# A change to a kernel

A Trainium2 kernel in raw Bass. Each change is traced through the code before it is run; then its result is given, and at the end why.

## The inputs

The reference program's inputs, by name, type and shape:

~~~text
L0_attn_x: float32 [32, 256, 128]
L0_attn_qkv_w: float32 [128, 384]
L0_attn_qkv_b: float32 [384]
L0_attn_rq_w: float32 [128, 32]
L0_attn_rq_b: float32 [32]
L0_attn_rkv_w: float32 [128, 64]
L0_attn_rkv_b: float32 [64]
L0_attn_rout_w: float32 [32, 128]
L0_attn_rout_b: float32 [128]
L0_attn_out_w: float32 [128, 128]
L0_attn_out_b: float32 [128]
L0_attn_gl_w: float32 [8, 1]
L0_attn_gr_w: float32 [8, 1]
L0_ffn_weight: float32 [128, 128]
L0_ffn_ln_gamma: float32 [128]
L0_ffn_ln_beta: float32 [128]
L1_attn_W_qkv: float32 [128, 384]
L1_attn_b_qkv: float32 [384]
L1_attn_W_out: float32 [128, 128]
L1_attn_b_out: float32 [128]
L1_attn_w_sur: float32 [128]
L1_attn_b_sur: float32 []
L1_attn_threshold: float32 []
L1_ffn_w1_w: float32 [512, 128]
L1_ffn_w1_s: float32 [512]
L1_ffn_w2_w: float32 [512, 128]
L1_ffn_w2_s: float32 [512]
L1_ffn_h1_w: float32 [512, 512]
L1_ffn_h1_s: float32 [512]
L1_ffn_h2_w: float32 [512, 512]
L1_ffn_h2_s: float32 [512]
L1_ffn_w3_w: float32 [128, 512]
L1_ffn_w3_s: float32 [128]
~~~

## The kernel

This version passes the check below. Parts that the changes do not touch are left out, as marked.

~~~python
from contextlib import ExitStack
import numpy as np
import concourse.bass as bass
from concourse import mybir
F32 = mybir.dt.float32
BF16 = mybir.dt.bfloat16
I32 = mybir.dt.int32
ALU = mybir.AluOpType
ACT = mybir.ActivationFunctionType
AX_X = mybir.AxisListType.X
P = 128
NB, T, D = 32, 256, 128
BLK = T // P
H, HD = 16, 8
HP = H // 2
NLAT, LH, LD = 64, 4, 32
POOL = T // NLAT
HID = 512
HC = HID // P
BANK = 512
# ... lines 21 to 29 left out
SCOLS = H * T + H * P
UNIT = 2 * BANK
UNITS = SCOLS // UNIT
def shape_constants():
    bf = np.dtype("bfloat16")
# ... lines 35 to 38 left out
    own = (k < q)
    first = own | ((q == 0) & (k == 0))
# ... lines 41 to 49 stand in the diff
        chunk = (b * P + q) // POOL
# ... lines 51 to 57 stand in the diff
        sel[MLO + h, h, :] = 1
    for p in range(LH // 2):
# ... lines 60 to 71 left out
class Sequence:
    def __init__(self, t, lag):
        self.t, self.lag = t, lag
    def index(self):
        return self.t - self.lag
class Signal:
    def __init__(self, sem, per=1, step=1, start=0):
        self.sem, self.per, self.step, self.start = sem, per, step, start
    def at(self, s, n=None):
        n = self.per if n is None else n
        each = self.per * self.step
        return s.t * each + (n * self.step + self.start - s.lag * each)
# ... lines 84 to 97 stand in the diff
    def use(self, run, name):
        before = 0
# ... lines 100 to 107 left out
        self.ap, self.full, self.free, self.count = buffer.ap, buffer.full, buffer.free, count
    def wait_free(self, pe):
        pe.wait_ge(self.free, self.count + 1)
    def wait_full(self, eng):
        eng.wait_ge(self.full, self.count + 1)
    def wait_drained(self, eng):
        eng.wait_ge(self.free, self.count + 2)
# ... lines 115 to 117 left out
def build(nc, A, out):
    ctx = ExitStack()
    with ctx:
        def sb(name, shape, dt=F32):
            return ctx.enter_context(nc.sbuf_tensor(name, list(shape), dt))
# ... lines 123 to 125 left out
        def sig(name, per=1, step=1, start=0):
            s = Signal(sem(name), per, step, start)
            if start:
# ... lines 129 to 137 stand in the diff
        w_rq, b_rq = sb("w_rq", [P, LD]), sb("b_rq", [LD, 1])
# ... lines 139 to 148 left out
        h1t, h2t = sb("h1t", [P, HC, HID]), sb("h2t", [P, HC, HID])
        s1, s2, g1, g2 = (sb(n, [P, HC]) for n in ("s1", "s2", "g1", "g2"))
# ... lines 151 to 154 left out
        zc, zs = sb("zc", [P, SCOLS]), sb("zs", [P, SCOLS])
# ... lines 156 to 172 left out
        xn, xf = sb("xn", [P, BLK, D]), sb("xf", [P, BLK, D])
# ... lines 174 to 190 left out
        local, lat = sb("local", [P, BLK, D]), sb("lat", [P, BLK, LD])
# ... lines 192 to 195 left out
        mixed, out_t = gr, sb("out_t", [P, T])
# ... lines 197 to 202 left out
        xn1_t = sb("xn1_t", [P, T])
# ... lines 204 to 208 left out
        emb = sb("emb", [P, BLK, 2 * D])
# ... lines 210 to 231 stand in the diff
            for k, ap in enumerate(aps):
                full, free = sem(f"{name}_full{k}"), sig(f"{name}_free{k}", start=1).sem
# ... lines 234 to 236 left out
        unit = ring("unit", [pu[:, 0, :], pu[:, 1, :]], UNIT_USES)
        misc = ring("misc", [pm[:, 0, :], pm[:, 1, :]], MISC_USES)
        avuse = ring("av", [pav[:, :]], AV_USES)
# ... lines 240 to 249 left out
        xn_ready, xres_ready, xf_ready = sig("xn_ready", start=1), sig("xres_ready", start=1), sig("xf_ready")
# ... lines 251 to 255 left out
        stacked = [sig("stacked0", 3, 16, start=1), sig("stacked1", 3, 16, start=1)]
# ... lines 257 to 261 left out
        var1, rstd1, xn1_ready, x1res_ready = sig("var1"), sig("rstd1"), sig("xn1_ready"), sig("x1res_ready")
        imp_ready, eimp_ready = sig("imp_ready"), sig("eimp_ready")
# ... lines 264 to 271 stand in the diff
        dve_link = {F: sig("dve_first", DVE_LINKS[F]), M: sig("dve_middle", DVE_LINKS[M]), L: sig("dve_last", DVE_LINKS[L]), E: sig("dve_end", DVE_LINKS[E])}
        act_link = {M: sig("act_middle", 2), L: sig("act_last", 1)}
        pool_link = {M: sig("pool_middle", 3)}
        class Links:
# ... lines 276 to 282 left out
                    after(self.eng)
# ... lines 284 to 290 stand in the diff
        def phases(eng, iteration):
            for phase in PHASES:
# ... lines 293 to 302 left out
        for name, dst in (("ident", ident), ("ident_bf", ident_bf), ("win0", win0), ("win1", win1), ("cau0", cau0),
                          ("cau1", cau1), ("winl", winl), ("winl_t", winl_t), ("sel", sel), ("lat_cols", lat_cols), ("lat_rows", lat_rows),
                          ("lat_ones", rv_st)):
# ... lines 306 to 322 left out
        for dst, name in ((s1, "L1_ffn_w1_s"), (s2, "L1_ffn_w2_s"), (g1, "L1_ffn_h1_s"), (g2, "L1_ffn_h2_s")):
            loads.append((dst[:], A[name + "_cols"]))
        x_seq = A["L0_attn_x"].rearrange("b (k p) d -> b p k d", p=P)
        out_seq = out.rearrange("b (k p) d -> b p k d", p=P)
        x_chunk = A["L0_attn_x"].rearrange("b t d -> (b t) d").rearrange("(c n p) d -> c p n d", p=P, n=PRE)
        @block.sync
        def _(sp):
# ... lines 330 to 337 left out
            def stack(layer, s, run):
# ... lines 339 to 350 left out
                if layer == 0 and run.middle is not None:
                    unit(run, f"exp{UNITS - 1}").wait_full(sp)
                    apart(sp)
                if layer == 1 and run.last is not None:
                    unit(run, f"cosh{UNITS - 1}").wait_full(sp)
                    apart(sp)
                half = P // 2
                for e in range(2):
                    sp.dma_start(q_st[layer][e * half:(e + 1) * half, :, e, :],
# ... lines 360 to 378 stand in the diff
            phases(sp, iteration)
            sp.wait_ge(out_done.sem, out_done.at(Sequence(NB - 1, 0)))
        @block.vector
        def _(dve):
# ... lines 383 to 483 left out
            def heads_reduced(u, n, blocks, op, negate):
                heads, width = (8, P) if n < 2 else (4, T)
                h = 8 * n if n < 2 else 4 * (n - 2)
                dst = blocks[0 if n < 2 else 1][:, h:h + heads]
                u.wait_full(dve)
                V.tensor_reduce(out=dst, in_=u.ap.rearrange("p (h k) -> p h k", k=width), axis=AX_X, op=op, negate=negate).then_inc(u.free, 1)
# ... lines 490 to 534 left out
            def gate_logits(m):
                dve.wait_ge(gsum_ready.sem, gsum_ready.at(m))
                V.tensor_reduce(out=glog[:], in_=gl[:].rearrange("p k (h d) -> p (k h) d", d=HD), axis=AX_X, op=ALU.add).then_inc(glog_ready.sem, 1)
            def gate_sigmoid(m):
                dve.wait_ge(gexp_ready.sem, gexp_ready.at(m))
                V.tensor_scalar(gate[:], gexp[:], 0.5, 0.5, ALU.mult, ALU.add).then_inc(gate_ready.sem, 1)
# ... lines 541 to 584 left out
            def spikes(l, link):
                dve.wait_ge(eimp_ready.sem, eimp_ready.at(l))
                link(V.tensor_scalar(eimp[:], eimp[:], 1.0, None, ALU.add))
                link(V.reciprocal(eimp[:], eimp[:]))
                V.tensor_scalar(spike[:], eimp[:], thresh[:], None, ALU.is_gt).then_inc(spike_ready.sem, 1)
# ... lines 590 to 603 left out
            def sum_cosh(l, n):
                c = slice(n * UNIT, (n + 1) * UNIT)
                dve.wait_ge(sqrt_done.sem, sqrt_done.at(l, n + 1))
                V.tensor_tensor(zc[:, c], zc[:, c], zs[:, c], ALU.add).then_inc(sum_done.sem, 1)
            def least_squares(l, link):
                dve.wait_ge(zln_ready.sem, zln_ready.at(l))
                z3 = zd[:].rearrange("p (k h) -> p k h", k=BLK)
                link(V.scalar_tensor_tensor(nmax[1][:], z3, -1.0, z3, ALU.mult, ALU.mult))
                link(V.tensor_copy(nmax2[1][:, :, 0:H], nmax[1][:]))
                V.tensor_tensor(nmax2[1][:, :, MLO:MLO + H], nmax[1][:], nmax2[1][:, :, 0:H], ALU.subtract).then_inc(nmax_ready[1].sem, 1)
            def shift(run, l, n):
                c = slice(n * UNIT, (n + 1) * UNIT)
                dve.wait_ge(sq_done[n % 2].sem, sq_done[n % 2].at(l, n // 2 + 1))
# ... lines 617 to 638 stand in the diff
                    if f and n == 3:
# ... lines 640 to 661 stand in the diff
                    if l:
# ... lines 663 to 667 left out
                if f:
                    split(0, f, link[F])
                if m:
# ... lines 671 to 712 stand in the diff
                for one in link.values():
                    one.end()
            phases(dve, iteration)
        @block.gpsimd
        def _(pool):
            G = nc.gpsimd
            RMAX, RADD = bass.bass_isa.ReduceOp.max, bass.bass_isa.ReduceOp.add
            pool.wait_ge(cols_ready, 1)
            G.partition_all_reduce(wall[:], wcol[:], P, RADD).then_inc(all_ready, 1)
# ... lines 722 to 750 left out
            def gate_products(run, link):
                misc(run, "rem").wait_drained(pool)
                G.tensor_tensor(d4(gr), d4(remote), bc(gate_r[:].unsqueeze(1), [P, BLK * H, HD]), ALU.mult)
                avuse(run, "avT0").wait_drained(pool)
                link(G.tensor_tensor(d4(gl), d4(local), bc(gate_l[:].unsqueeze(1), [P, BLK * H, HD]), ALU.mult))
                G.tensor_tensor(gl[:], gl[:], gr[:], ALU.add).then_inc(gsum_ready.sem, 1)
            def mix(m, link):
# ... lines 758 to 760 left out
                G.tensor_tensor(mixed[:], gr[:], remote[:], ALU.add).then_inc(mixed_ready.sem, 1)
            def square(l, n):
# ... lines 763 to 768 stand in the diff
                c = prob1[:, n * UNIT:(n + 1) * UNIT]
                t = c.rearrange("p (h q) -> p h q", q=T)[:, :, 0:P] if n < 4 else c.rearrange("p (h q) -> p h q", q=P)
# ... lines 771 to 778 stand in the diff
                if l:
                    if e:
# ... lines 781 to 790 stand in the diff
                if f:
                    if m:
                        misc(run, "y0").wait_drained(pool)
                    pool.wait_ge(x_in.sem, x_in.at(f))
                    G.tensor_tensor(xres[:], x[:], bc(b_out0[:].unsqueeze(1), [P, BLK, D]), ALU.add).then_inc(xres_ready.sem, 1)
# ... lines 796 to 808 left out
        def _(act):
            S = nc.scalar
            act.wait_ge(weights_ready, 1)
            LOG_EXP, GELU = "natural_log_exp_and_others", "gelu_and_others"
# ... lines 813 to 831 left out
            def copied(u, dst, src):
                u.wait_full(act)
                S.activation(dst, src, ACT.Copy).then_inc(u.free, 1)
# ... lines 835 to 845 left out
            def importance_exp(run, m):
                if run.last:
                    act.wait_ge(spike_ready.sem, spike_ready.at(run.last))
                act.wait_ge(imp_ready.sem, imp_ready.at(m))
                S.activation(eimp[:], imp[:], ACT.Exp, scale=-1.0).then_inc(eimp_ready.sem, 1)
            def norm_exps(m, link):
                act.wait_ge(mink_ready.sem, mink_ready.at(m))
                link(S.activation(lnw[:], mink[:], ACT.Ln))
                S.activation(rnom[:], lnw[:], ACT.Exp, scale=-0.5)
                link(S.activation(nom[:], lnw[:], ACT.Exp, scale=0.5))
                S.activation(epos[:], nom[:], ACT.Exp)
                S.activation(eneg[:], nom[:], ACT.Exp, scale=-1.0).then_inc(exps_ready.sem, 1)
            def operands1(run, m):
                u = misc(run, "embT")
                u.wait_full(act)
                if run.first:
                    act.wait_ge(parts_ready[0].sem, parts_ready[0].at(run.first))
                S.activation(qk_t[:], u.ap, ACT.Copy).then_inc(u.free, 1)
                u.wait_drained(act)
                hi_part(1, run.first, m)
            def silu(run, l, c):
# ... lines 867 to 890 stand in the diff
                S.activation(zd[:], zmin[:], ACT.Ln).then_inc(zln_ready.sem, 1)
            def log(l, n):
                c = slice(n * UNIT, (n + 1) * UNIT)
                act.wait_ge(sum_done.sem, sum_done.at(l, n + 1))
                S.activation(zs[:, c], zc[:, c], ACT.Ln).then_inc(ln_done.sem, 1)
            def square_log(l, n):
                c = slice(n * UNIT, (n + 1) * UNIT)
                act.wait_ge(ln_done.sem, ln_done.at(l, n + 1))
                S.activation(zs[:, c], zs[:, c], ACT.Square).then_inc(sq_done[1].sem, 1)
            def weights1(run, n):
                c = slice(n * UNIT, (n + 1) * UNIT)
# ... lines 902 to 918 stand in the diff
                    latent_weights(run)
# ... lines 920 to 978 stand in the diff
                    one.end()
            phases(act, iteration)
        @block.tensor
        def _(pe):
            PE = nc.tensor
            pe.wait_ge(weights_ready, 1)
            def scores_by_query(u, layer, n, masks):
# ... lines 986 to 989 left out
                for b in range(2):
                    bank = u.ap[:, b * BANK:(b + 1) * BANK]
                    for s in range(per):
# ... lines 993 to 999 stand in the diff
                for b in range(2):
# ... lines 1001 to 1005 left out
                    for s, hp in enumerate(pairs):
# ... lines 1007 to 1009 left out
                        if shifts:
                            products += [(u.ap[:, o + e * w:o + (e + 1) * w], sel[:, 2 * hp + e, :], m_t[layer][:, queries]) for e in range(2)]
# ... lines 1012 to 1020 stand in the diff
                    for g in range(4):
# ... lines 1022 to 1028 stand in the diff
                    for v in range(4):
                        last = PE.transpose(use_t.ap[:, k * BANK + v * P:k * BANK + (v + 1) * P], o_t[:, v, k * P:(k + 1) * P], ident[:])
                last.then_inc(use_t.full, 1)
            def transposed(u, srcs):
                u.wait_free(pe)
                for n, src in enumerate(srcs):
                    last = PE.transpose(u.ap[:, n * P:(n + 1) * P], src, ident[:])
                last.then_inc(u.full, 1)
            def maxima_t(u, layer, s):
                pe.wait_ge(nmax_ready[layer].sem, nmax_ready[layer].at(s))
                u.wait_free(pe)
                for k in range(BLK):
                    last = PE.transpose(u.ap.bitcast(BF16)[:, k * P:(k + 1) * P], nmax2[layer][:, k, :], ident_bf[:])
                last.then_inc(u.full, 1)
            def project0(run):
                u = misc(run, "qk")
                misc(run, "xT").wait_drained(pe)
                u.wait_free(pe)
                PE.matmul(u.ap[:, 0:T], w_qkv0[:, 0:D], xn_t[:], start=True, stop=True)
                PE.matmul(u.ap[:, T:2 * T], w_qkv0[:, D:2 * D], xn_t[:], start=True, stop=True).then_inc(u.full, 1)
# ... lines 1049 to 1061 left out
            def latent_scores(run, m):
# ... lines 1063 to 1067 left out
                PE.matmul(u.ap, ident_bf[:], winl[:], start=False, stop=True).then_inc(u.full, 1)
            def latent_scores_t(run):
                u = misc(run, "lexp")
                misc(run, "mT").wait_drained(pe)
                u.wait_free(pe)
# ... lines 1073 to 1079 stand in the diff
                misc(run, "lexp").wait_drained(pe)
                pe.wait_ge(rv_ready.sem, rv_ready.at(m))
                for p in range(LH // 2):
                    last = PE.matmul(u.ap[0:2 * LD, 0:T], rv_st[:, p, :], prob_l[:, p, :], start=(p == 0), stop=(p == LH // 2 - 1))
                last.then_inc(u.full, 1)
            def latent_tokens(run):
                misc(run, "lo").wait_drained(pe)
# ... lines 1087 to 1118 left out
            def project1(run, m):
                pe.wait_ge(xn1_ready.sem, xn1_ready.at(m))
                transposed(misc(run, "x1T"), [xn1[:, 0, :], xn1[:, 1, :]])
                misc(run, "x1T").wait_drained(pe)
                for k, name in enumerate(("qkv1a", "qkv1b")):
                    u = misc(run, name)
                    u.wait_free(pe)
                    PE.matmul(u.ap[:, 0:3 * D], xn1_t[:, k * P:(k + 1) * P], w_qkv1[:], start=True, stop=True).then_inc(u.full, 1)
            def feed1(run, c):
                u = misc(run, f"f1_{c}")
# ... lines 1129 to 1137 stand in the diff
                    o = 2 * a + c
                    for k in range(HC):
# ... lines 1140 to 1147 stand in the diff
                    c = slice(k * P, (k + 1) * P)
                    for n in range(HC):
                        last = PE.matmul(u.ap[:, c], hid3[:, n, c], w3t[:, n, :], start=(n == 0), stop=(n == HC - 1))
                last.then_inc(u.full, 1)
            def outputs_t(run):
                avuse(run, "avT1").wait_drained(pe)
                transposed(misc(run, "yT"), [y1[:, 0, :], y1[:, 1, :]])
            def output(run):
                misc(run, "yT").wait_drained(pe)
                u = misc(run, "y1")
                u.wait_free(pe)
                for k in range(BLK):
                    c = slice(k * P, (k + 1) * P)
# ... lines 1161 to 1199 stand in the diff
                    if m:
# ... lines 1201 to 1207 left out
                    if m and n == 5:
# ... lines 1209 to 1248 stand in the diff
       "L0_ffn_ln_beta", "L1_attn_W_qkv", "L1_attn_b_qkv", "L1_attn_W_out", "L1_attn_b_out", "L1_attn_w_sur", "L1_attn_b_sur",
# ... lines 1250 to 1269 left out
~~~

## The check

Each version is built for the chip and then run in the instruction-level simulator with its race detector on. The run must end, and the outputs must be finite and agree with the reference within bounds. A version can fail by a data race, a semaphore race, a deadlock, NaN or inf, wrong values, a read of memory that it has not written, or a refusal by the build. The simulator fills memory that was never written with NaN and refuses most reads of bytes that still belong to an earlier tile.

## Change 1, to the kernel above

~~~diff
--- before.py
+++ after.py
@@ -41,9 +41,9 @@
     prev = (k >= q) & (k >= 1)
     neg = lambda ok: np.where(ok, 0.0, -BIG)
     c["win0"] = np.tile(neg(first), (1, 4)).astype(bf)
-    c["win1"] = np.tile(np.concatenate([neg(prev), neg(own)], 1), (1, 2)).astype(bf)
+    c["win1"] = np.concatenate([neg(prev), neg(own)], 1).astype(bf)
     c["cau0"] = np.tile(-neg(k <= q), (1, 4)).astype(bf)
-    c["cau1"] = np.tile(np.concatenate([np.zeros((P, P)), -neg(k <= q)], 1), (1, 2)).astype(bf)
+    c["cau1"] = np.concatenate([np.zeros((P, P)), -neg(k <= q)], 1).astype(bf)
     lat = np.arange(NLAT)[None, :]
     blocks = []
     for b in range(BLK):
@@ -51,7 +51,7 @@
         blocks.append(np.tile(neg((lat < chunk) | ((chunk == 0) & (lat == 0))), (1, LH)))
     c["winl"] = np.concatenate(blocks, 1).astype(bf)
     ok = (np.arange(P)[:, None] % NLAT) < np.arange(T)[None, :] // POOL
-    c["winl_t"] = np.tile(neg(ok), (1, LH // 2)).astype(bf)
+    c["winl_t"] = neg(ok).astype(bf)
     sel = np.zeros((P, H + LH // 2, P), np.float32)
     for h in range(H):
         sel[h, h, :] = 1
@@ -84,14 +84,22 @@
 class Phase:
     def __init__(self, t0, trips, stages):
         self.t0, self.trips, self.stages = t0, trips, stages
-LAG = {"first": 0, "middle": 1, "last": 2, "end": 3}
-PHASES = [Phase(0, 1, ("first",)), Phase(1, 1, ("first", "middle")), Phase(2, 1, ("first", "middle", "last")),
-          Phase(3, NB - 3, ("first", "middle", "last", "end")),
-          Phase(NB, 1, ("middle", "last", "end")), Phase(NB + 1, 1, ("last", "end")), Phase(NB + 2, 1, ("end",))]
+LAG = {"first": 0, "middle": 1, "last": 2, "end": 3, "out": 4}
+def pipeline_phases():
+    deepest = max(LAG.values())
+    at_work = lambda t: tuple(n for n, lag in LAG.items() if 0 <= t - lag < NB)
+    single = lambda t: Phase(t, 1, at_work(t))
+    head, tail = range(deepest + 1), range(NB, NB + deepest)
+    return [single(t) for t in head] + [Phase(deepest + 1, NB - deepest - 1, tuple(LAG))] + [single(t) for t in tail]
+PHASES = pipeline_phases()
 class Run:
     def __init__(self, phase, t):
         self.phase, self.t = phase, t
-        self.first, self.middle, self.last, self.end = (Sequence(t, LAG[n]) if n in phase.stages else None for n in LAG)
+        self.first, self.middle, self.last, self.end, self.out = (Sequence(t, LAG[n]) if n in phase.stages else None for n in LAG)
+    def before(self):
+        if self.phase.trips > 1:
+            return Run(self.phase, self.t - 1)
+        return next(Run(p, self.t - 1) for p in PHASES if p.t0 <= self.t - 1 < p.t0 + p.trips)
 class Buffer:
     def __init__(self, ap, uses, full, free):
         self.ap, self.uses, self.full, self.free = ap, uses, full, free
@@ -129,9 +137,9 @@
                 ahead.append(s)
             return s
         ident, ident_bf = sb("ident", [P, P]), sb("ident_bf", [P, P], BF16)
-        win0, win1 = sb("win0", [P, BANK], BF16), sb("win1", [P, BANK], BF16)
-        cau0, cau1 = sb("cau0", [P, BANK], BF16), sb("cau1", [P, BANK], BF16)
-        winl, winl_t = sb("winl", [P, BANK], BF16), sb("winl_t", [P, BANK], BF16)
+        win0, win1 = sb("win0", [P, BANK], BF16), sb("win1", [P, T], BF16)
+        cau0, cau1 = sb("cau0", [P, BANK], BF16), sb("cau1", [P, T], BF16)
+        winl, winl_t = sb("winl", [P, BANK], BF16), sb("winl_t", [P, T], BF16)
         sel = sb("sel", [P, H + LH // 2, P], BF16)
         lat_cols, lat_rows = sb("lat_cols", [P, LH // 2, LD]), sb("lat_rows", [LD, LH])
         w_qkv0, b_qk0, b_v0 = sb("w_qkv0", [P, 3 * D]), sb("b_qk0", [P, 2]), sb("b_v0", [P, D])
@@ -210,22 +218,21 @@
         x1res, spike = sb("x1res", [P, BLK, D]), sb("spike", [P, BLK])
         zmin, zsq, zsr, zd = (sb(n, [P, BLK * H]) for n in ("zmin", "zsq", "zsr", "zd"))
         prob1 = zs
-        y1 = sb("y1", [P, BLK, D])
-        hid1, hid2 = sb("hid1", [P, HC, T]), sb("hid2", [P, HC, T])
-        hid3 = hid1
-        xffn, xout = sb("xffn", [P, BLK, D]), sb("xout", [P, BLK, D])
+        y1 = local
+        hid1, hid2, hid3 = (sb(n, [P, HC, T]) for n in ("hid1", "hid2", "hid3"))
+        xatt, xold = sb("xatt", [P, BLK, D]), sb("xold", [P, BLK, D])
         scr = nc.dram_tensor("scr", [2, 2, P, len(SLOTS), T], BF16, kind="Internal").ap()
         pu = ctx.enter_context(nc.psum_tensor("pu", [P, 2, UNIT], F32))
         pav = ctx.enter_context(nc.psum_tensor("pav", [P, 2 * BANK], F32))
         pm = ctx.enter_context(nc.psum_tensor("pm", [P, 2, BANK], F32))
-        F, M, L, E = "first", "middle", "last", "end"
+        F, M, L, E, O = "first", "middle", "last", "end", "out"
         UNIT_USES = ([(M, f"max{n}") for n in range(UNITS)] + [(L, f"min{n}") for n in range(UNITS)]
                      + [use for n in range(UNITS) for use in ((M, f"exp{n}"), (L, f"cosh{n}"))]
                      + [(L, f"sub{n}") for n in range(UNITS)])
-        MISC_USES = [(E, "yT"), (M, "lmax"), (E, "y1"), (M, "mT"), (F, "xT"), (F, "qk"), (M, "lexp"), (M, "lo"), (M, "loT"), (M, "latT"),
-                     (M, "rem"), (L, "f1_0"), (L, "f1_1"), (L, "f1_2"), (L, "f1_3"), (F, "rqkv"), (F, "v"), (L, "f2_0"), (L, "f2_1"),
-                     (M, "mixT"), (M, "y0"), (L, "f3_0"), (M, "x1T"), (M, "qkv1a"), (M, "qkv1b"), (L, "f3_1"), (L, "mT1"), (L, "yffn"),
-                     (M, "embT")]
+        MISC_USES = [(M, "lmax"), (M, "mT"), (F, "xT"), (E, "yT"), (F, "qk"), (E, "y1"), (M, "lexp"), (M, "lo"), (M, "loT"), (M, "latT"),
+                     (M, "rem"), (E, "f2_0"), (E, "f2_1"), (L, "f1_0"), (L, "f1_1"), (L, "f1_2"), (L, "f1_3"), (F, "rqkv"), (F, "v"),
+                     (M, "mixT"), (M, "y0"), (M, "x1T"), (M, "qkv1a"), (M, "qkv1b"), (L, "mT1"), (O, "yffn"),
+                     (E, "f3_0"), (M, "embT"), (E, "f3_1")]
         AV_USES = [(E, "av1"), (E, "avT1"), (M, "av0"), (M, "avT0")]
         def ring(name, aps, uses):
             buffers = []
@@ -264,8 +271,11 @@
         mink_ready, exps_ready, emb_ready = (sig(n) for n in ("mink_ready", "exps_ready", "emb_ready"))
         v1_ready, spike_ready = sig("v1_ready"), sig("spike_ready")
         zmin_ready, zsr_ready, zsum_ready, zln_ready = (sig(n) for n in ("zmin_ready", "zsr_ready", "zsum_ready", "zln_ready"))
-        squared, sqrt_done, sum_done, ln_done, exp1_done, masked1 = (
-            sig(n, UNITS) for n in ("squared", "sqrt_done", "sum_done", "ln_done", "exp1_done", "masked1"))
+        sqrt_done, sum_done, ln_done, exp1_done, masked1 = (
+            sig(n, UNITS) for n in ("sqrt_done", "sum_done", "ln_done", "exp1_done", "masked1"))
+        SQUARED_BY_POOL = (1, 4)
+        squared = [sig("squared_act", UNITS - len(SQUARED_BY_POOL)), sig("squared_pool", len(SQUARED_BY_POOL))]
+        hid2_ready, hid3_ready, xold_ready = sig("hid2_ready"), sig("hid3_ready"), sig("xold_ready")
         sq_done = [sig(f"sq_done{k}", UNITS // 2) for k in range(2)]
         sil_ready = sig("sil_ready", HC)
         out_done = sig("out_done", 1, 16, start=1)
@@ -284,7 +294,7 @@
             def end(self):
                 assert self.n == self.counter.per, (self.counter.sem, self.n)
         def links_of(eng, counters, run):
-            seqs = {F: run.first, M: run.middle, L: run.last, E: run.end}
+            seqs = {F: run.first, M: run.middle, L: run.last, E: run.end, O: run.out}
             return {n: Links(eng, c, seqs[n]) for n, c in counters.items() if seqs[n] is not None}
         def apart(eng):
             eng.sem_inc(passed, 1)
@@ -360,19 +370,19 @@
                                  scr[layer, 0].rearrange("(p e d) s t -> e (d s) p t", e=2, d=HD)[e]).then_inc(stacked[layer].sem, 16)
                 sp.dma_start(k_st[layer][:], scr[layer, 1].rearrange("(p r) s t -> (r s) p t", p=HP)).then_inc(stacked[layer].sem, 16)
             def iteration(run):
-                f, m, e = run.first, run.middle, run.end
+                f, m, o = run.first, run.middle, run.out
                 if f:
                     sp.wait_ge(xn_ready.sem, xn_ready.at(f, 0))
                     apart(sp)
                     sp.wait_ge(xres_ready.sem, xres_ready.at(f, 0))
                     apart(sp)
                     sp.dma_start(x[:], x_seq[bass.ds(f.index(), 1)].rearrange("o p k d -> p (o k) d")).then_inc(x_in.sem, 16)
-                if e:
-                    misc(run, "y1").wait_drained(sp)
-                    apart(sp)
-                    sp.dma_start(out_seq[bass.ds(e.index(), 1)].rearrange("o p k d -> p (o k) d"), xout[:]).then_inc(out_done.sem, 16)
                 if f:
                     stack(0, f, run)
+                if o:
+                    misc(run, "yffn").wait_drained(sp)
+                    apart(sp)
+                    sp.dma_start(out_seq[bass.ds(o.index(), 1)].rearrange("o p k d -> p (o k) d"), xold[:]).then_inc(out_done.sem, 16)
                 if m:
                     stack(1, m, run)
             sp.wait_ge(zeros_set, 2)
@@ -617,22 +627,31 @@
                 u = unit(run, f"sub{n}")
                 u.wait_full(dve)
                 V.tensor_tensor(zc[:, c], zs[:, c], u.ap, ALU.add).then_inc(u.free, 1)
-            def feed_forward_out(run, l):
+            def hidden(run, name, dst, g, a):
+                u = misc(run, f"{name}_{a}")
+                u.wait_full(dve)
+                for c in range(2):
+                    o = 2 * a + c
+                    last = V.tensor_scalar(dst[:, o, :], u.ap[:, c * T:(c + 1) * T], g[:, o:o + 1], None, ALU.mult)
+                last.then_inc(u.free, 1)
+            def attention_out(run, e):
+                u = misc(run, "y1")
+                u.wait_full(dve)
+                if run.out:
+                    dve.wait_ge(xold_ready.sem, xold_ready.at(run.out))
+                V.tensor_tensor(xatt[:], u.ap[:, 0:T].rearrange("p (k d) -> p k d", k=BLK), x1res[:], ALU.add).then_inc(u.free, 1)
+            def output(run, o):
                 u = misc(run, "yffn")
                 u.wait_full(dve)
-                dve.wait_ge(x1res_ready.sem, x1res_ready.at(l))
-                V.tensor_tensor(xffn[:], u.ap[:, 0:T].rearrange("p (k d) -> p k d", k=BLK), x1res[:], ALU.add).then_inc(u.free, 1)
-            def output(run, e):
-                u = misc(run, "y1")
-                u.wait_full(dve)
-                dve.wait_ge(out_done.sem, out_done.at(e, 0))
-                V.tensor_tensor(xout[:], u.ap[:, 0:T].rearrange("p (k d) -> p k d", k=BLK), xffn[:], ALU.add).then_inc(u.free, 1)
+                V.tensor_tensor(xold[:], u.ap[:, 0:T].rearrange("p (k d) -> p k d", k=BLK), xold[:], ALU.add).then_inc(u.free, 1)
             def iteration(run):
-                f, m, l, e = run.first, run.middle, run.last, run.end
+                f, m, l, e, o = run.first, run.middle, run.last, run.end, run.out
                 link = links_of(dve, dve_link, run)
                 zblocks = [zmin[:, 0:H], zmin[:, H:2 * H]]
                 nblocks = [nmax[0][:, 0, 0:H], nmax[0][:, 1, 0:H]]
                 for n in range(UNITS):
+                    if m:
+                        heads_reduced(unit(run, f"max{n}"), n, nblocks, ALU.max, True)
                     if f and n == 1:
                         dve.wait_ge(x_in.sem, x_in.at(f))
                         moments(st, mv, ve, x, LN_EPS, var0, link[F])
@@ -640,22 +659,21 @@
                         normed(xn, x, mv, rs, rstd0, f).then_inc(xn_ready.sem, 1)
                         dve.wait_ge(xn_ready.sem, xn_ready.at(f))
                         moments(st, mv, ve2, xn, FFN_LN_EPS, var0b, link[F])
-                    if e and n == 4:
-                        head_norm(1, avuse(run, "avT1"), y1, link[E], spike)
-                    if m:
-                        heads_reduced(unit(run, f"max{n}"), n, nblocks, ALU.max, True)
                 if m:
                     latent_maxima(run, m, link[M])
-                if e:
-                    output(run, e)
-                if l:
-                    spikes(l, link[L])
                 if f:
                     normed(xf, xn, mv, rs2, rstd0b, f).then_inc(xf_ready.sem, 1)
-                if l:
-                    for n in range(UNITS):
+                for n in range(UNITS):
+                    if l:
                         heads_reduced(unit(run, f"min{n}"), n, zblocks, ALU.min, False)
+                    if e and n == 1:
+                        head_norm(1, avuse(run, "avT1"), y1, link[E], spike)
+                if l:
                     clamp_minima(run)
+                if e:
+                    attention_out(run, e)
+                if l:
+                    spikes(l, link[L])
                 if f:
                     pool_tokens(run, f, link[F])
                 for n in range(UNITS):
@@ -671,42 +689,60 @@
                     remote_bias(run)
                 if l:
                     sum_minima(l)
-                    for n in range(UNITS):
+                    for n in range(3):
                         sum_cosh(l, n)
+                if e:
+                    hidden(run, "f2", hid2, g1, 0)
+                if l:
+                    sum_cosh(l, 3)
                 if m:
                     head_norm(0, avuse(run, "avT0"), local, link[M])
-                if l:
+                if e:
+                    hidden(run, "f2", hid2, g1, 1)
+                if l:
+                    sum_cosh(l, 4)
+                if m:
+                    gate_logits(m)
+                if l:
+                    sum_cosh(l, 5)
                     for c in range(HC):
                         silu_product(run, l, c)
                 if m:
-                    gate_logits(m)
+                    gate_sigmoid(m)
                 if f:
                     latent_projections(run, f)
                     values0(run, f)
                 if m:
-                    gate_sigmoid(m)
                     layer0_out(run, m)
                 if f:
                     misc(run, "xT").wait_drained(dve)
                     clip_input(f)
                 if m:
                     moments(st1, mv1, ve1, x1, LN_EPS, var1, link[M])
+                if l:
+                    least_squares(l, link[L])
+                if m:
                     normed(xn1, x1, mv1, rs1, rstd1, m).then_inc(xn1_ready.sem, 1)
                     importance(m, link[M])
                     projections1(run, m, link[M])
+                if l:
+                    shift(run, l, 0)
+                if o:
+                    output(run, o)
+                if l:
+                    shift(run, l, 1)
+                if m:
                     sinh_series(m, link[M])
-                if l:
-                    least_squares(l, link[L])
-                    shift(run, l, 0)
-                    shift(run, l, 1)
-                if m:
                     embedding(m, link[M])
-                if l:
-                    feed_forward_out(run, l)
+                if e:
+                    hidden(run, "f3", hid3, g2, 0)
+                if l:
                     shift(run, l, 2)
                     shift(run, l, 3)
                 if m:
                     split(1, m, link[M])
+                if e:
+                    hidden(run, "f3", hid3, g2, 1)
                 if l:
                     shift(run, l, 4)
                     shift(run, l, 5)
@@ -763,6 +799,10 @@
                 c = slice(n * UNIT, (n + 1) * UNIT)
                 pool.wait_ge(ln_done.sem, ln_done.at(l, n + 1))
                 G.tensor_tensor(zs[:, c], zs[:, c], zs[:, c], ALU.mult).then_inc(sq_done[0].sem, 1)
+            def square_cosh(run, l, n):
+                c = slice(n * UNIT, (n + 1) * UNIT)
+                unit(run, f"cosh{n}").wait_drained(pool)
+                G.tensor_tensor(zs[:, c], zc[:, c], zc[:, c], ALU.mult).then_inc(squared[1].sem, 1)
             def causal(l, n):
                 pool.wait_ge(exp1_done.sem, exp1_done.at(l, n + 1))
                 apart(pool)
@@ -771,8 +811,12 @@
                 G.affine_select(out=t, in_=t, compare_op=ALU.is_ge, fill=0.0, base=0, pattern=[[0, 4 if n < 4 else 8], [1, P]],
                                 channel_multiplier=-1).then_inc(masked1.sem, 1)
             def iteration(run):
-                f, m, l, e = run.first, run.middle, run.last, run.end
+                f, m, l, e, o = run.first, run.middle, run.last, run.end, run.out
                 link = links_of(pool, pool_link, run)
+                if o:
+                    pool.wait_ge(out_done.sem, out_done.at(o, 0))
+                    apart(pool)
+                    G.tensor_copy(xold[:], xatt[:]).then_inc(xold_ready.sem, 1)
                 if f:
                     power(rs, ve, var0, rstd0, f)
                     power(rs2, ve2, var0b, rstd0b, f)
@@ -781,10 +825,15 @@
                         avuse(run, "av1").wait_full(pool)
                     apart(pool)
                     G.tensor_copy(v_st[1][:, :, :, 0:HD], v_new[:].rearrange("p k (h d) -> p k h d", d=HD)).then_inc(v1_ready.sem, 1)
+                    if e:
+                        misc(run, "y1").wait_drained(pool)
                     G.tensor_tensor(x1res[:], x1[:], bc(b_out1[:].unsqueeze(1), [P, BLK, D]), ALU.add).then_inc(x1res_ready.sem, 1)
-                if m:
-                    for n in range(UNITS):
+                for n in range(UNITS):
+                    if m:
                         window(run, n)
+                    if l and n in SQUARED_BY_POOL:
+                        square_cosh(run, l, n)
+                if m:
                     window_edge(m)
                     gate_products(run, link[M])
                     mix(m, link[M])
@@ -867,24 +916,22 @@
                 u = misc(run, f"f1_{c}")
                 u.wait_full(act)
                 S.activation(hid1[:, c, :], u.ap[:, 0:T], ACT.Silu, scale=s1[:, c:c + 1]).then_inc(sil_ready.sem, 1)
-            def gelu(run, name, dst, g, a):
-                u = misc(run, f"{name}_{a}")
-                u.wait_full(act)
-                for c in range(2):
-                    o = 2 * a + c
-                    last = S.activation(dst[:, o, :], u.ap[:, c * T:(c + 1) * T], ACT.Gelu, scale=g[:, o:o + 1])
-                last.then_inc(u.free, 1)
+            def gelu(layer, done):
+                flat = layer[:].rearrange("p c t -> p (c t)")
+                S.activation(flat, flat, ACT.Gelu).then_inc(done.sem, 1)
             def square_cosh(run, n):
                 c = slice(n * UNIT, (n + 1) * UNIT)
                 unit(run, f"cosh{n}").wait_drained(act)
-                S.activation(zs[:, c], zc[:, c], ACT.Square).then_inc(squared.sem, 1)
+                S.activation(zs[:, c], zc[:, c], ACT.Square).then_inc(squared[0].sem, 1)
             def minima_root(l, link):
                 act.wait_ge(zmin_ready.sem, zmin_ready.at(l))
                 link(S.activation(zsq[:], zmin[:], ACT.Square))
                 S.activation(zsr[:], zsq[:], ACT.Sqrt, bias=minus1[:]).then_inc(zsr_ready.sem, 1)
             def root(l, n):
                 c = slice(n * UNIT, (n + 1) * UNIT)
-                act.wait_ge(squared.sem, squared.at(l, n + 1))
+                by_pool = n in SQUARED_BY_POOL
+                earlier = sum((k in SQUARED_BY_POOL) == by_pool for k in range(n + 1))
+                act.wait_ge(squared[by_pool].sem, squared[by_pool].at(l, earlier))
                 S.activation(zs[:, c], zs[:, c], ACT.Sqrt, bias=minus1[:]).then_inc(sqrt_done.sem, 1)
             def minima_log(l):
                 act.wait_ge(zsum_ready.sem, zsum_ready.at(l))
@@ -902,17 +949,19 @@
                 unit(run, f"sub{n}").wait_drained(act)
                 S.activation(prob1[:, c], zc[:, c], ACT.Exp, scale=-SCALE).then_inc(exp1_done.sem, 1)
             def iteration(run):
-                f, m, l, e = run.first, run.middle, run.last, run.end
+                f, m, l, e, o = run.first, run.middle, run.last, run.end, run.out
                 link = links_of(act, act_link, run)
                 if e:
                     copied(avuse(run, "av1"), o_t[:].rearrange("p v t -> p (v t)"), pav[:, :])
-                    u = misc(run, "yT")
-                    copied(u, out_t[:], u.ap[:, 0:T])
                 if m:
                     u = misc(run, "mT")
                     copied(u, m_t[0][:], u.ap.bitcast(BF16)[:, 0:T])
                 if f:
                     transposes0(run, f)
+                if e:
+                    u = misc(run, "yT")
+                    copied(u, out_t[:], u.ap[:, 0:T])
+                if f:
                     operands0(run, f)
                 S.preload_act_table_set(LOG_EXP)
                 if m:
@@ -920,59 +969,65 @@
                 for n in range(UNITS + 1):
                     if m and n < UNITS:
                         weights0(run, n)
-                    if l and n:
+                    if l and n and n - 1 not in SQUARED_BY_POOL:
                         square_cosh(run, n - 1)
                 if m:
                     u = misc(run, "latT")
                     copied(u, lat_t[:], u.ap[0:LD, 0:T])
                 if l:
                     minima_root(l, link[L])
-                    for n in range(UNITS):
+                    for n in range(4):
                         root(l, n)
                 if m:
                     copied(avuse(run, "av0"), o_t[:].rearrange("p v t -> p (v t)"), pav[:, :])
+                if l:
+                    root(l, 4)
+                    root(l, 5)
                 if l:
                     for c in range(HC):
                         silu(run, l, c)
                 S.preload_act_table_set(GELU)
                 if m:
                     gate_tanh(m)
-                if l:
-                    gelu(run, "f2", hid2, g1, 0)
-                    gelu(run, "f2", hid2, g1, 1)
+                if o:
+                    misc(run.before(), "f3_0").wait_drained(act)
+                    misc(run.before(), "f3_1").wait_drained(act)
+                    gelu(hid3, hid3_ready)
+                if e:
+                    misc(run, "f2_0").wait_drained(act)
+                    misc(run, "f2_1").wait_drained(act)
+                    gelu(hid2, hid2_ready)
+                S.preload_act_table_set(LOG_EXP)
+                if l:
+                    minima_log(l)
                 if m:
                     u = misc(run, "mixT")
                     copied(u, out_t[:], u.ap[:, 0:T])
                 if l:
-                    gelu(run, "f3", hid3, g2, 0)
-                if m:
-                    u = misc(run, "x1T")
-                    copied(u, xn1_t[:], u.ap[:, 0:T])
-                if l:
-                    gelu(run, "f3", hid3, g2, 1)
-                S.preload_act_table_set(LOG_EXP)
-                if l:
-                    minima_log(l)
                     log(l, 0)
                     log(l, 1)
                     square_log(l, 1)
+                    log(l, 2)
+                if m:
+                    u = misc(run, "x1T")
+                    copied(u, xn1_t[:], u.ap[:, 0:T])
+                if l:
                     u = misc(run, "mT1")
                     copied(u, m_t[1][:], u.ap.bitcast(BF16)[:, 0:T])
-                if m:
-                    importance_exp(run, m)
-                    norm_exps(m, link[M])
-                if l:
-                    log(l, 2)
                     log(l, 3)
                     square_log(l, 3)
                     weights1(run, 0)
+                if m:
+                    importance_exp(run, m)
+                    norm_exps(m, link[M])
+                if l:
                     weights1(run, 1)
-                if m:
-                    operands1(run, m)
-                if l:
                     log(l, 4)
                     log(l, 5)
                     square_log(l, 5)
+                if m:
+                    operands1(run, m)
+                if l:
                     for n in range(2, UNITS):
                         weights1(run, n)
                 for one in link.values():
@@ -993,7 +1048,10 @@
                         h = (8 * n if n < 2 else 4 * (n - 2)) + per * b + s
                         PE.matmul(bank[:, s * width:(s + 1) * width], q_st[layer][:, h // 2, h % 2, q], k_st[layer][:, h // 2, 0:width],
                                   start=(s == 0), stop=False)
-                    last = PE.matmul(bank, ident_bf[:], masks[0 if n < 2 else 1][:], start=False, stop=True)
+                    mask = masks[0 if n < 2 else 1]
+                    wide = mask.shape[1]
+                    for o in range(0, BANK, wide):
+                        last = PE.matmul(bank[:, o:o + wide], ident_bf[:], mask[:], start=False, stop=(o + wide == BANK))
                 last.then_inc(u.full, 1)
             def scores_by_key(u, layer, n, scores, shifts):
                 u.wait_free(pe)
@@ -1012,9 +1070,10 @@
                     for k, (dst, a, b_) in enumerate(products):
                         last = PE.matmul(dst, a, b_, start=(k == 0), stop=(k == len(products) - 1))
                 last.then_inc(u.full, 1)
-            def attend(use, layer, prob):
-                use.wait_free(pe)
-                for v in range(4):
+            def attend(use, layer, prob, groups=range(4)):
+                if 0 in groups:
+                    use.wait_free(pe)
+                for v in groups:
                     for g in range(4):
                         h = 4 * v + g
                         PE.matmul(use.ap[32 * g:32 * g + 32, v * T:(v + 1) * T], v_st[layer][:, 0, h, :], prob[:, h * T:(h + 1) * T], start=True, stop=False)
@@ -1022,7 +1081,8 @@
                         h = 4 * v + g
                         last = PE.matmul(use.ap[32 * g:32 * g + 32, v * T + P:(v + 1) * T], v_st[layer][:, 1, h, :],
                                          prob[:, H * T + h * P:H * T + (h + 1) * P], start=False, stop=True)
-                last.then_inc(use.full, 1)
+                if 3 in groups:
+                    last.then_inc(use.full, 1)
             def attended_t(use_t, layer):
                 use_t.wait_free(pe)
                 for k in range(BLK):
@@ -1073,7 +1133,8 @@
                 for p in range(LH // 2):
                     PE.matmul(u.ap[:, p * T:(p + 1) * T], rk_m[:, 2 * p:2 * p + 2, :].rearrange("p h l -> p (h l)"), rq_t[:], start=(p == 0), stop=False)
                     PE.matmul(u.ap[:, p * T:(p + 1) * T], sel[:, H + p, :], m_t[0][:], start=False, stop=False)
-                PE.matmul(u.ap, ident_bf[:], winl_t[:], start=False, stop=True).then_inc(u.full, 1)
+                    last = PE.matmul(u.ap[:, p * T:(p + 1) * T], ident_bf[:], winl_t[:], start=False, stop=(p == LH // 2 - 1))
+                last.then_inc(u.full, 1)
             def latent_attend(run, m):
                 u = misc(run, "lo")
                 u.wait_free(pe)
@@ -1129,9 +1190,7 @@
                 u.wait_free(pe)
                 PE.matmul(u.ap[:, 0:T], w1t[:, c * P:(c + 1) * P], xn1_t[:], start=True, stop=True)
                 PE.matmul(u.ap[:, T:2 * T], w2t[:, c * P:(c + 1) * P], xn1_t[:], start=True, stop=True).then_inc(u.full, 1)
-            def feed(run, name, a, w, src, prior):
-                for p in prior:
-                    misc(run, p).wait_drained(pe)
+            def feed(run, name, a, w, src):
                 u = misc(run, f"{name}_{a}")
                 u.wait_free(pe)
                 for c in range(2):
@@ -1140,8 +1199,6 @@
                         last = PE.matmul(u.ap[:, c * T:(c + 1) * T], w[:, k, o * P:(o + 1) * P], src[:, k, :], start=(k == 0), stop=(k == HC - 1))
                 last.then_inc(u.full, 1)
             def feed_out(run):
-                misc(run, "f3_0").wait_drained(pe)
-                misc(run, "f3_1").wait_drained(pe)
                 u = misc(run, "yffn")
                 u.wait_free(pe)
                 for k in range(BLK):
@@ -1161,39 +1218,43 @@
                     last = PE.matmul(u.ap[:, c], out_t[:, c], w_out1[:], start=True, stop=True)
                 last.then_inc(u.full, 1)
             def iteration(run):
-                f, m, l, e = run.first, run.middle, run.last, run.end
+                f, m, l, e, o = run.first, run.middle, run.last, run.end, run.out
                 maxima = lambda *units: [scores_by_query(unit(run, f"max{n}"), 0, n, (win0, win1)) for n in units if m]
+                minima = lambda *units: [scores_by_query(unit(run, f"min{n}"), 1, n, (cau0, cau1)) for n in units if l]
                 shifts = lambda *units: [scores_by_key(unit(run, f"sub{n}"), 1, n, False, True) for n in units if l]
                 if m:
                     pe.wait_ge(stacked[0].sem, stacked[0].at(m))
-                maxima(0)
+                maxima(0, 1)
                 if e:
                     pe.wait_ge(v1_ready.sem, v1_ready.at(e))
                     pe.wait_ge(masked1.sem, masked1.at(e))
-                    attend(avuse(run, "av1"), 1, prob1)
-                maxima(1, 2)
+                for v in range(4):
+                    if e:
+                        attend(avuse(run, "av1"), 1, prob1, [v])
+                    maxima(v + 2)
+                if m:
+                    latent_scores(run, m)
                 if e:
                     attended_t(avuse(run, "avT1"), 1)
-                maxima(3, 4)
+                if l:
+                    pe.wait_ge(stacked[1].sem, stacked[1].at(l))
+                minima(0)
+                if m:
+                    maxima_t(misc(run, "mT"), 0, m)
+                minima(1)
+                if f:
+                    pe.wait_ge(xf_ready.sem, xf_ready.at(f))
+                    transposed(misc(run, "xT"), [xn[:, 0, :], xn[:, 1, :], xf[:, 0, :], xf[:, 1, :]])
+                minima(2)
                 if e:
                     outputs_t(run)
-                if m:
-                    latent_scores(run, m)
-                maxima(5)
+                minima(3)
+                if f:
+                    project0(run)
+                minima(4)
                 if e:
                     output(run)
-                if m:
-                    maxima_t(misc(run, "mT"), 0, m)
-                if l:
-                    pe.wait_ge(stacked[1].sem, stacked[1].at(l))
-                for n in range(UNITS):
-                    if f and n == 1:
-                        pe.wait_ge(xf_ready.sem, xf_ready.at(f))
-                        transposed(misc(run, "xT"), [xn[:, 0, :], xn[:, 1, :], xf[:, 0, :], xf[:, 1, :]])
-                    if f and n == 3:
-                        project0(run)
-                    if l:
-                        scores_by_query(unit(run, f"min{n}"), 1, n, (cau0, cau1))
+                minima(5)
                 if m:
                     latent_scores_t(run)
                 for n in range(UNITS):
@@ -1209,40 +1270,43 @@
                         latent_back(run)
                 if m:
                     latent_project(run)
+                if e:
+                    misc(run.before(), "f1_2").wait_drained(pe)
+                    misc(run.before(), "f1_3").wait_drained(pe)
+                    feed(run, "f2", 0, h1t, hid1)
+                if m:
                     pe.wait_ge(masked0.sem, masked0.at(m))
                     attend(avuse(run, "av0"), 0, prob0)
-                if l:
-                    feed1(run, 0)
-                    feed1(run, 1)
+                if e:
+                    feed(run, "f2", 1, h1t, hid1)
                 if m:
                     attended_t(avuse(run, "avT0"), 0)
                 if l:
-                    feed1(run, 2)
-                    feed1(run, 3)
+                    for c in range(HC):
+                        feed1(run, c)
                 if f:
                     project_latent(run, f)
                     project_values0(run)
-                if l:
-                    feed(run, "f2", 0, h1t, hid1, ("f1_2", "f1_3"))
-                    feed(run, "f2", 1, h1t, hid1, ())
                 if m:
                     layer0_out(run, m)
-                if l:
-                    feed(run, "f3", 0, h2t, hid2, ("f2_0", "f2_1"))
-                if m:
                     project1(run, m)
                 if l:
-                    feed(run, "f3", 1, h2t, hid2, ())
                     maxima_t(misc(run, "mT1"), 1, l)
                     misc(run, "mT1").wait_drained(pe)
                 shifts(0, 1)
-                if l:
+                if o:
+                    pe.wait_ge(hid3_ready.sem, hid3_ready.at(o))
                     feed_out(run)
-                shifts(2)
+                if e:
+                    pe.wait_ge(hid2_ready.sem, hid2_ready.at(e))
+                    feed(run, "f3", 0, h2t, hid2)
                 if m:
                     pe.wait_ge(emb_ready.sem, emb_ready.at(m))
                     transposed(misc(run, "embT"), [emb[:, 0, 0:D], emb[:, 1, 0:D], emb[:, 0, D:2 * D], emb[:, 1, D:2 * D]])
-                shifts(3, 4, 5)
+                shifts(2, 3)
+                if e:
+                    feed(run, "f3", 1, h2t, hid2)
+                shifts(4, 5)
             phases(pe, iteration)
 _IN = ["L0_attn_x", "L0_attn_qkv_w", "L0_attn_qkv_b", "L0_attn_rq_w", "L0_attn_rq_b", "L0_attn_rkv_w", "L0_attn_rkv_b", "L0_attn_rout_w",
        "L0_attn_rout_b", "L0_attn_out_w", "L0_attn_out_b", "L0_attn_gl_w", "L0_attn_gr_w", "L0_ffn_weight", "L0_ffn_ln_gamma",
~~~

### Trace

1. The diff, in order.
- Masks `win1`, `cau1`, `winl_t` shrink from 512 to 256 columns; PE now adds them per half bank.
- `LAG` gains `"out": 4`; `PHASES` is generated; `Run` gains `out` and `before()`.
- `y1 = local`; `hid3` gets its own buffer; `xffn`/`xout` become `xatt`/`xold`.
- `MISC_USES` is reordered over the two `pm` banks.
- `squared` splits into an ACT and a Pool semaphore; `hid2_ready`, `hid3_ready`, `xold_ready` are new.
- SP stores `xold` for stage out, after `stack(0, ...)`.
- DVE gets `hidden`, `attention_out`, a new `output` and a new order.
- Pool gets the `xold` copy, `square_cosh` and a wait on `y1`.
- ACT gets in-place `gelu` and reordered copies and roots.
- PE interleaves `av1` with the maxima, and the f2, f3 and yffn products move to later stages.

2. Masks. `for o in range(0, BANK, wide)`: `win0` has wide 512, one product; `win1` has wide 256, o = 0 and 256, with stop on the second. All use `start=False` after the scores' start in that bank, so they add. The old tiles were two equal copies, so the sums are unchanged. `winl_t` is added per p inside the same accumulation group. Closed.

3. Phases. With NB = 32, head is t = 0..4, the loop covers t = 5..31 (27 trips), tail is t = 32..35. At t = 4 all five stages work; at t = 34 `("end", "out")`; at t = 35 `("out",)` alone. `before()` at t = 5 uses the loop's own phase for t = 4, which has the same five stages, so that extrapolation is sound. At t = 32 it yields the loop phase at 31. Closed.

4. Ring order. PE issues lmax, mT, xT, yT, qk, y1, lexp, lo, loT, latT, rem, f2_0, f2_1, f1_0..f1_3, rqkv, v, mixT, y0, x1T, qkv1a, qkv1b, mT1, yffn, f3_0, embT, f3_1. That is the list, 29 uses before and after. The ring's split over banks is in lines left out.

5. Does a cycle form? ACT drains mT, xT, yT, qk in PE's order. `outputs_t` waits for avT1 drained, which DVE does after min1, and min1 precedes it on PE. The f2_1 product needs rem drained, not av0; ACT copies av0 after root 3; DVE reaches `head_norm(0, ...)` after sum 3. ACT's gelu needs f2_0 and f2_1 drained, both earlier than `least_squares` on DVE. No cycle appears in the printed lines.

6. `y1 = local`. Does `head_norm(1, ...)` overwrite `local` while Pool still reads it? DVE waited for y0 full in the trip before, and PE issues that product after its wait on `mixed_ready`, which Pool gives after its last read of `local`. In the other direction, `attention_out` waits for y1 full, whose product waited on yT drained, so the transposes of `y1` are over before `head_norm(0, ...)`. Closed.

7. `hid1`, `hid2`, `hid3`. f2 waits f1_2 and f1_3 drained of `run.before()`; the next silu waits an f1 full from a later PE product, and the Trainium skill's TensorE page says matmuls complete in program order. The f3 product waits `hid2_ready`. `hidden` f3 rewrites `hid3` only after `output` waited for yffn full. Closed.

8. `squared[1]`. Pool uses units 1 and 4; `earlier` is 1 at n = 1 and 2 at n = 4. For ACT, units 0, 2, 3, 5 give 1, 2, 3, 4. Counts agree. `zs` is also `prob1`; cosh products follow `attend` on PE, so cosh drained comes after those reads. Closed.

9. `attention_out` dropped the wait on `x1res_ready`. From t = 4 it waits `xold_ready.at(run.out)`, and Pool's copy at t comes after its `x1res` add at t − 1. At t = 3 Pool's later `gsum_ready` of t = 2 was already met by DVE. Pool's rewrite is held by `misc(run, "y1").wait_drained(pool)`. Closed.

10. Who orders Pool's read of `xatt`? At t = 4 `out_done.at(o, 0)` is 4·16 + (1 − 64) = 1, the start value, so it orders nothing. But Pool at t = 3 waited for y1 drained, which `attention_out` increments. From t = 5 `out_done` follows SP's yffn wait, hence DVE's `output`, later than `attention_out` on DVE. Closed.

11. Who orders `xold` on DVE? Pool writes it: `G.tensor_copy(xold[:], xatt[:]).then_inc(xold_ready.sem, 1)`. DVE reads and rewrites it in `output`, whose only wait is `u.wait_full(dve)` on yffn. The sole wait on `xold_ready` is in `attention_out`, under `if run.out`, and `attention_out` is called only `if e`. At t = 4..34 both e and o work, so the wait precedes `output` in DVE order.

12. At t = 35 e is None: 35 − 3 = 32 is not below NB. DVE runs `output` alone and never waits for `xold_ready`. Could yffn full carry the order? `feed_out` waits `hid3_ready`, which ACT gives after f3_0 and f3_1 of t = 34 are drained by DVE. None of these comes after Pool's copy at t = 35. Pool itself waits `out_done` of sequence 30, the store that SP issues at t = 34.

13. So at t = 35 DVE's add on `xold` is unordered with Pool's copy into `xold`, and also with the store of sequence 30, which reads `xold`; DVE waits on neither. `phases` has lines left out, but no printed line puts a barrier between phases. If DVE ran first, sequence 31 would also lose its feed-forward term.

14. Forecast. Ring order, aliases and counts hold; the unordered pair in the final trip is present on every schedule, since no semaphore path joins the two engines there. The race detector is expected to report Pool's or the store's access to `xold` against DVE's `output`. Wrong values would be the second consequence.

Verdict before the run: it fails with a data race (chance of passing: 10 in 100).

### Result

The version failed with a data race.

~~~text
RaceCondition: Single-core race (core 0)
READ(xold) without proper synchronization with prior op WRITE(xold) which is Pool instruction #1161, but this READ is only synchronized with Pool instructions through #1160.
Prior Instruction I-3013 :  PL TensorCopy out=[dt.float32@xold_set:[[256, 128], [1, 256]]] in=[dt.float32@xatt_set:[[256, 128], [1, 256]]]  update:S[xold_ready]++1
Current Instruction I-2438 : DVE TensorTensor wait:S[misc_full1]>=448 out=[dt.float32@xold_set:[[256, 128], [1, 256]]] in=[dt.float32@pm_set+512:[[1024, 128], [1, 256]], dt.float32@xold_set:[[256, 128], [1, 256]]] op=AluOpType.add  update:S[misc_free1]++1
~~~

## Trying a fix

Steps 11 to 13 found this: Pool #1161 is the `G.tensor_copy` into `xold`, and DVE I-2438 is `output`'s add, waiting only for `misc_full1` at 448. A repair must make `output` itself wait for `xold_ready`; `attention_out` keeps its wait, which protects `xatt`.

~~~diff
--- before.py
+++ after.py
@@ -644,4 +644,5 @@
                 u = misc(run, "yffn")
                 u.wait_full(dve)
+                dve.wait_ge(xold_ready.sem, xold_ready.at(o))
                 V.tensor_tensor(xold[:], u.ap[:, 0:T].rearrange("p (k d) -> p k d", k=BLK), xold[:], ALU.add).then_inc(u.free, 1)
             def iteration(run):
~~~

In the trip with `out` alone, `output` now follows Pool's copy. That copy waits for the previous store through `out_done`, so the store is ordered too. In trips 4 to 34 the wait repeats one already met. Pool's copy needs nothing from the same trip's `output`, so no cycle forms. The next increment follows SP's store and hence this wait. A hidden fault in left-out lines is the remaining risk. Chance of passing: 88 in 100.

The patched version passed the check.

The run confirms that one wait inside `output` removes the report and exposes no further fault; the patched version was not run on a chip. It cures the fault. The patch takes back no part of the change. In trips 4 to 34 `attention_out` has already met the same count, so only the last trip gains order: there DVE's add can no longer run ahead of Pool's copy, as it must not. The forecast's "must" is too strict: the wait need not stand in `output` itself, since any wait that DVE meets in that trip before the add, and that follows Pool's copy, would give the same order.

## Why change 1 failed

The deciding rule, from the Trainium skill's architecture overview, is that engines run in parallel and synchronise only through semaphores; a wait in a stage that has ended is not executed in that trip, so it cannot order that trip's copy. Before the change DVE itself wrote `xffn`, so no other engine filled the SBUF tensor that `output` added to the product, and `output` waited on `out_done` before it wrote `xout`. A chip is exposed too: the copy can overwrite an add that runs first, and sequence 31's feed-forward term is then lost.

The trace in hindsight. Steps 11 and 12 decided it: the guarded wait, then t = 35, where end is absent. Step 4 left the bank split open; `pm_set+512` and 448 = 14 · 32 fit alternating banks. Step 13 left a barrier in `phases` open; the result shows none that orders the add after the copy. Its second pair, the store of sequence 30 against the add, is not named by the message; the patched version orders it as well, since Pool's copy waits for `out_done` first.

To carry over. When a pipeline stage is added and its buffer is filled by another engine, check, for every trip in which the consuming stage runs, that a chain of waits executed for that trip orders the fill before the use. A wait in a stage that has already ended gives none; a wait in the consuming stage itself is the simplest way to be sure.
